# GpSimd queue: how the indirect scatter DMAs into `slots` and `out` are held back (new `turn` tile, `turn_ready` semaphore and `gate_dmas` helper, with the in-loop waits rearranged)

A Trainium2 kernel in raw Bass, reviewed for correctness before it was run.

## The reference

~~~python
import numpy as np
import jax
import jax.numpy as jnp
def _softmax(x, axis=-1):
    return jax.nn.softmax(x, axis=axis)
def _gelu(x):
    return jax.nn.gelu(x, approximate=True)
def _silu(x):
    return jax.nn.silu(x)
def _sigmoid(x):
    return jax.nn.sigmoid(x)
def _layernorm(x, axis=-1, eps=1e-05):
    m = jnp.mean(x, axis=axis, keepdims=True)
    v = jnp.var(x, axis=axis, keepdims=True)
    return (x - m) / jnp.sqrt(v + eps)
def _scatter_add(tgt, idx, src, axis=0):
    return tgt.at[idx].add(src)
def _segment_sum(src, seg, n):
    return jax.ops.segment_sum(src, seg, n)
kernel_name = 'mk_audio_tower_d2_tok_audfeat512_r4_273de5'
def setup_inputs(seed: int=0):
    np.random.seed(seed)
    _w = jnp.asarray
    def _rec_inputs():
        import jax
        import jax.numpy as jnp
        _rk = jax.random.key(seed)
        x = -0.000605797 + 1.00053 * jax.random.normal(jax.random.fold_in(_rk, 1), (32, 250, 64), jnp.float32)
        return x
    x = _rec_inputs()
    def _L0_tok_setup():
        import jax, jax.numpy as jnp
        import numpy as np
        PATCH_SIZES = [4, 8, 16]
        B, S, D, H = (32, 250, 64, 128)
        key = jax.random.key(seed)
        ks = jax.random.split(key, 8)
        inp = {'x': jax.random.normal(ks[0], (B, S, D), dtype=jnp.float32)}
        for i, p in enumerate(PATCH_SIZES):
            fan_in = p * D
            inp[f'W{i}'] = jax.random.normal(ks[1 + 2 * i], (H, fan_in), dtype=jnp.float32) / np.sqrt(fan_in).astype(np.float32)
            inp[f'b{i}'] = jax.random.normal(ks[2 + 2 * i], (H,), dtype=jnp.float32) * 0.01
        inp['pos'] = jax.random.normal(ks[7], (1, 250, H), dtype=jnp.float32)
        return inp
    _L0_tok_all = _L0_tok_setup()
    _L0_tok_in = {k: v for k, v in _L0_tok_all.items() if k in ('W0', 'b0', 'W1', 'b1', 'W2', 'b2', 'pos')}
    del _L0_tok_all
    def _L0_attn_setup():
        import jax, jax.numpy as jnp
        import numpy as np
        DT = 0.01
        DAMP_MIN = 0.0005
        key = jax.random.key(seed)
        ks = jax.random.split(key, 6)
        B_batch, L, Din, N = (4, 1024, 128, 64)
        u = jax.random.normal(ks[0], (B_batch, L, Din), dtype=jnp.float32)
        A_real = jax.random.normal(ks[1], (N,), dtype=jnp.float32) * 0.1 - DAMP_MIN
        A_imag = jax.random.normal(ks[2], (N,), dtype=jnp.float32)
        B_mat = jax.random.normal(ks[3], (N, Din), dtype=jnp.float32) * 0.02
        C_mat = jax.random.normal(ks[4], (Din, N), dtype=jnp.float32) * 0.02
        D_vec = jax.random.normal(ks[5], (Din,), dtype=jnp.float32)
        return {'u': u, 'A_real': A_real, 'A_imag': A_imag, 'B_mat': B_mat, 'C_mat': C_mat, 'D_vec': D_vec}
    _L0_attn_all = _L0_attn_setup()
    _L0_attn_in = {k: v for k, v in _L0_attn_all.items() if k in ('A_real', 'A_imag', 'B_mat', 'C_mat', 'D_vec')}
    del _L0_attn_all
    def _L0_ffn_setup():
        import jax, jax.numpy as jnp
        import numpy as np
        B, S, D, E, O = (256, 64, 128, 16, 128)
        key = jax.random.key(seed)
        k_x, k_wg, k_bg, k_we, k_be = jax.random.split(key, 5)
        scale_g = 1.0 / np.sqrt(D)
        scale_e = 1.0 / np.sqrt(D)
        return {'x': jax.random.normal(k_x, (B, S, D), dtype=jnp.float32), 'Wg': jax.random.uniform(k_wg, (D, E), jnp.float32, -scale_g, scale_g), 'bg': jax.random.uniform(k_bg, (E,), jnp.float32, -scale_g, scale_g), 'We': jax.random.uniform(k_we, (E, D, O), jnp.float32, -scale_e, scale_e), 'be': jax.random.uniform(k_be, (E, O), jnp.float32, -scale_e, scale_e)}
    _L0_ffn_all = _L0_ffn_setup()
    _L0_ffn_in = {k: v for k, v in _L0_ffn_all.items() if k in ('Wg', 'bg', 'We', 'be')}
    del _L0_ffn_all
    def _L1_attn_setup():
        import jax, jax.numpy as jnp
        import numpy as np
        B, S, D = (8, 1024, 128)
        EPS = 1e-06
        def _forward(x_seq, Wq, bq, Wk, bk, Wv, bv, Wa, ba):
            q = jax.nn.relu(jnp.einsum('bsd,ed->bse', x_seq, Wq) + bq)
            k = jax.nn.relu(jnp.einsum('bsd,ed->bse', x_seq, Wk) + bk)
            v = jnp.einsum('bsd,ed->bse', x_seq, Wv) + bv
            a = jax.nn.sigmoid(jnp.einsum('bsd,ed->bse', x_seq, Wa) + ba)
            qs, ks_, vs, as_ = (jnp.swapaxes(t, 0, 1) for t in (q, k, v, a))
            def step(carry, inp):
                s, z = carry
                q_t, k_t, v_t, a_t = inp
                s = a_t[:, :, None] * s + k_t[:, :, None] * v_t[:, None, :]
                z = a_t * z + k_t
                num = jnp.einsum('bi,bij->bj', q_t, s)
                den = jnp.sum(q_t * z, axis=-1, keepdims=True) + EPS
                return ((s, z), num / den)
            s0 = jnp.zeros((x_seq.shape[0], x_seq.shape[2], x_seq.shape[2]), x_seq.dtype)
            z0 = jnp.zeros((x_seq.shape[0], x_seq.shape[2]), x_seq.dtype)
            _, ys = jax.lax.scan(step, (s0, z0), (qs, ks_, vs, as_))
            return jnp.swapaxes(ys, 0, 1)
        key = jax.random.key(seed)
        ks = jax.random.split(key, 9)
        scale = 1.0 / np.sqrt(D)
        inp = {'x_seq': jax.random.normal(ks[0], (B, S, D), dtype=jnp.float32), 'Wq': jax.random.uniform(ks[1], (D, D), jnp.float32, -scale, scale), 'bq': jax.random.uniform(ks[2], (D,), jnp.float32, -scale, scale), 'Wk': jax.random.uniform(ks[3], (D, D), jnp.float32, -scale, scale), 'bk': jax.random.uniform(ks[4], (D,), jnp.float32, -scale, scale), 'Wv': jax.random.uniform(ks[5], (D, D), jnp.float32, -scale, scale), 'bv': jax.random.uniform(ks[6], (D,), jnp.float32, -scale, scale), 'Wa': jax.random.uniform(ks[7], (D, D), jnp.float32, -scale, scale), 'ba': jax.random.uniform(ks[8], (D,), jnp.float32, -scale, scale)}
        return inp
    _L1_attn_all = _L1_attn_setup()
    _L1_attn_in = {k: v for k, v in _L1_attn_all.items() if k in ('Wq', 'bq', 'Wk', 'bk', 'Wv', 'bv', 'Wa', 'ba')}
    del _L1_attn_all
    def _L1_ffn_setup():
        import jax, jax.numpy as jnp
        import numpy as np
        CAPACITY_FACTOR = 1.2
        key = jax.random.key(seed)
        k1, k2, k3 = jax.random.split(key, 3)
        B, S, D, E = (8, 1024, 128, 16)
        x = jax.random.normal(k1, (B, S, D), dtype=jnp.float32)
        switch_w = jax.random.normal(k2, (E, D), dtype=jnp.float32) * 0.02
        switch_b = jnp.zeros((E,), dtype=jnp.float32)
        expert_w = jax.random.normal(k3, (E, D, D), dtype=jnp.float32) * 0.02
        expert_b = jnp.zeros((E, D), dtype=jnp.float32)
        return {'x': x, 'switch_w': switch_w, 'switch_b': switch_b, 'expert_w': expert_w, 'expert_b': expert_b}
    _L1_ffn_all = _L1_ffn_setup()
    _L1_ffn_in = {k: v for k, v in _L1_ffn_all.items() if k in ('switch_w', 'switch_b', 'expert_w', 'expert_b')}
    del _L1_ffn_all
    return {'x': x, 'L0_tok_W0': _L0_tok_in['W0'], 'L0_tok_b0': _L0_tok_in['b0'], 'L0_tok_W1': _L0_tok_in['W1'], 'L0_tok_b1': _L0_tok_in['b1'], 'L0_tok_W2': _L0_tok_in['W2'], 'L0_tok_b2': _L0_tok_in['b2'], 'L0_tok_pos': _L0_tok_in['pos'], 'L0_attn_A_real': _L0_attn_in['A_real'], 'L0_attn_A_imag': _L0_attn_in['A_imag'], 'L0_attn_B_mat': _L0_attn_in['B_mat'], 'L0_attn_C_mat': _L0_attn_in['C_mat'], 'L0_attn_D_vec': _L0_attn_in['D_vec'], 'L0_ffn_Wg': _L0_ffn_in['Wg'], 'L0_ffn_bg': _L0_ffn_in['bg'], 'L0_ffn_We': _L0_ffn_in['We'], 'L0_ffn_be': _L0_ffn_in['be'], 'L1_attn_Wq': _L1_attn_in['Wq'], 'L1_attn_bq': _L1_attn_in['bq'], 'L1_attn_Wk': _L1_attn_in['Wk'], 'L1_attn_bk': _L1_attn_in['bk'], 'L1_attn_Wv': _L1_attn_in['Wv'], 'L1_attn_bv': _L1_attn_in['bv'], 'L1_attn_Wa': _L1_attn_in['Wa'], 'L1_attn_ba': _L1_attn_in['ba'], 'L1_ffn_switch_w': _L1_ffn_in['switch_w'], 'L1_ffn_switch_b': _L1_ffn_in['switch_b'], 'L1_ffn_expert_w': _L1_ffn_in['expert_w'], 'L1_ffn_expert_b': _L1_ffn_in['expert_b']}
def reference(x, L0_tok_W0, L0_tok_b0, L0_tok_W1, L0_tok_b1, L0_tok_W2, L0_tok_b2, L0_tok_pos, L0_attn_A_real, L0_attn_A_imag, L0_attn_B_mat, L0_attn_C_mat, L0_attn_D_vec, L0_ffn_Wg, L0_ffn_bg, L0_ffn_We, L0_ffn_be, L1_attn_Wq, L1_attn_bq, L1_attn_Wk, L1_attn_bk, L1_attn_Wv, L1_attn_bv, L1_attn_Wa, L1_attn_ba, L1_ffn_switch_w, L1_ffn_switch_b, L1_ffn_expert_w, L1_ffn_expert_b):
    import jax
    import jax.numpy as jnp
    def _L0_tok_ref(x, W0, b0, W1, b1, W2, b2, pos):
        import jax, jax.numpy as jnp
        import numpy as np
        PATCH_SIZES = [4, 8, 16]
        B, S, D, H = (32, 250, 64, 128)
        Ws = [W0, W1, W2]
        bs = [b0, b1, b2]
        batch, seq_len, d = x.shape
        min_len = seq_len - max(PATCH_SIZES) + 1
        embs = []
        for p, W, b in zip(PATCH_SIZES, Ws, bs):
            idx = jnp.arange(min_len)[:, None] + jnp.arange(p)[None, :]
            win = x[:, idx, :]
            Wk = W.reshape(-1, p, d)
            embs.append(jnp.einsum('blpd,hpd->blh', win, Wk) + b)
        out = jnp.stack(embs, axis=1).mean(axis=1)
        return out + pos[:, :min_len, :]
    def _L0_attn_ref(u, A_real, A_imag, B_mat, C_mat, D_vec):
        import jax, jax.numpy as jnp
        import numpy as np
        DT = 0.01
        DAMP_MIN = 0.0005
        L = u.shape[1]
        a_real = -jnp.abs(A_real) - DAMP_MIN
        A = jax.lax.complex(a_real, A_imag)
        denom = 1.0 - DT * 0.5 * A
        A_bar = (1.0 + DT * 0.5 * A) / denom
        B_bar = DT * B_mat.astype(jnp.complex64) / denom[:, None]
        k = jnp.arange(L, dtype=jnp.float32)
        A_pow = A_bar[:, None] ** k[None, :]
        v = jnp.einsum('bld,nd->bln', u.astype(jnp.complex64), B_bar)
        n_fft = 2 * L
        v_f = jnp.fft.fft(v, n=n_fft, axis=1)
        k_f = jnp.fft.fft(A_pow.T, n=n_fft, axis=0)
        y = jnp.fft.ifft(v_f * k_f[None, :, :], axis=1)[:, :L, :]
        y_out = jnp.einsum('bln,dn->bld', y, C_mat.astype(jnp.complex64)).real
        return y_out + u * D_vec
    def _L0_ffn_ref(x, Wg, bg, We, be):
        import jax, jax.numpy as jnp
        import numpy as np
        B, S, D, E, O = (256, 64, 128, 16, 128)
        scores = jax.nn.softmax(jnp.mean(x, axis=1) @ Wg + bg, axis=-1)
        idx = jnp.argmax(scores, axis=-1)
        gate = jnp.take_along_axis(scores, idx[:, None], axis=-1)
        W_sel = We[idx]
        b_sel = be[idx]
        y = jnp.einsum('bsd,bdo->bso', x, W_sel) + b_sel[:, None, :]
        return gate[:, :, None] * y
    def _L1_attn_ref(x_seq, Wq, bq, Wk, bk, Wv, bv, Wa, ba):
        import jax, jax.numpy as jnp
        import numpy as np
        B, S, D = (8, 1024, 128)
        EPS = 1e-06
        def _forward(x_seq, Wq, bq, Wk, bk, Wv, bv, Wa, ba):
            q = jax.nn.relu(jnp.einsum('bsd,ed->bse', x_seq, Wq) + bq)
            k = jax.nn.relu(jnp.einsum('bsd,ed->bse', x_seq, Wk) + bk)
            v = jnp.einsum('bsd,ed->bse', x_seq, Wv) + bv
            a = jax.nn.sigmoid(jnp.einsum('bsd,ed->bse', x_seq, Wa) + ba)
            qs, ks_, vs, as_ = (jnp.swapaxes(t, 0, 1) for t in (q, k, v, a))
            def step(carry, inp):
                s, z = carry
                q_t, k_t, v_t, a_t = inp
                s = a_t[:, :, None] * s + k_t[:, :, None] * v_t[:, None, :]
                z = a_t * z + k_t
                num = jnp.einsum('bi,bij->bj', q_t, s)
                den = jnp.sum(q_t * z, axis=-1, keepdims=True) + EPS
                return ((s, z), num / den)
            s0 = jnp.zeros((x_seq.shape[0], x_seq.shape[2], x_seq.shape[2]), x_seq.dtype)
            z0 = jnp.zeros((x_seq.shape[0], x_seq.shape[2]), x_seq.dtype)
            _, ys = jax.lax.scan(step, (s0, z0), (qs, ks_, vs, as_))
            return jnp.swapaxes(ys, 0, 1)
        return _forward(x_seq, Wq, bq, Wk, bk, Wv, bv, Wa, ba)
    def _L1_ffn_ref(x, switch_w, switch_b, expert_w, expert_b):
        import jax, jax.numpy as jnp
        import numpy as np
        CAPACITY_FACTOR = 1.2
        B, S, D = x.shape
        E = switch_w.shape[0]
        N = B * S
        xf = x.reshape(N, D)
        logits = xf @ switch_w.T + switch_b
        probs = jax.nn.softmax(logits, axis=-1)
        route_probs = jnp.max(probs, axis=-1)
        routes = jnp.argmax(probs, axis=-1)
        oh = jax.nn.one_hot(routes, E, dtype=jnp.int32)
        pos = jnp.take_along_axis(jnp.cumsum(oh, axis=0), routes[:, None], axis=1)[:, 0] - 1
        capacity = int(CAPACITY_FACTOR * N / E)
        keep = pos < capacity
        buf = jnp.zeros((E, capacity, D), dtype=xf.dtype).at[routes, pos].set(xf)
        y = jnp.einsum('ecd,efd->ecf', buf, expert_w) + expert_b[:, None, :]
        gathered = y[routes, jnp.minimum(pos, capacity - 1)]
        out = jnp.where(keep[:, None], gathered, xf) * route_probs[:, None]
        return out.reshape(B, S, D)
    h = _L0_tok_ref(x, L0_tok_W0, L0_tok_b0, L0_tok_W1, L0_tok_b1, L0_tok_W2, L0_tok_b2, L0_tok_pos)
    h = h + _L0_attn_ref(_layernorm(h, axis=-1), L0_attn_A_real, L0_attn_A_imag, L0_attn_B_mat, L0_attn_C_mat, L0_attn_D_vec)
    h = h + _L0_ffn_ref(_layernorm(h, axis=-1), L0_ffn_Wg, L0_ffn_bg, L0_ffn_We, L0_ffn_be)
    h = h + _L1_attn_ref(_layernorm(h, axis=-1), L1_attn_Wq, L1_attn_bq, L1_attn_Wk, L1_attn_bk, L1_attn_Wv, L1_attn_bv, L1_attn_Wa, L1_attn_ba)
    h = h + _L1_ffn_ref(_layernorm(h, axis=-1), L1_ffn_switch_w, L1_ffn_switch_b, L1_ffn_expert_w, L1_ffn_expert_b)
    return h
_drawn_inputs = setup_inputs
def setup_inputs(seed=0):
    import zlib
    import numpy as np
    out = dict(_drawn_inputs(seed))
    spreads = {'L1_ffn_switch_b': (0.0, 0.304), 'L1_ffn_expert_b': (0.0, 0.8)}
    factors = {'L0_tok_b0': 8.0,
     'L0_tok_b1': 5.995,
     'L0_tok_b2': 7.855,
     'L0_attn_A_real': 8.0,
     'L0_attn_A_imag': 8.0,
     'L0_attn_B_mat': 8.0,
     'L0_attn_C_mat': 8.0,
     'L0_ffn_be': 23.005,
     'L1_attn_bq': 8.0,
     'L1_attn_bk': 8.0,
     'L1_attn_Wa': 6.32,
     'L1_attn_ba': 47.579,
     'L1_ffn_expert_w': 4.84}
    for name, (base, spread) in spreads.items():
        noise = np.random.default_rng([zlib.crc32(name.encode()), seed]).standard_normal(out[name].shape)
        drawn = base * np.exp(spread * noise) if base else spread * noise
        out[name] = jnp.asarray(drawn.astype(out[name].dtype))
    for name, factor in factors.items():
        out[name] = (out[name] * factor).astype(out[name].dtype)
    return out
~~~

## The kernel before

This version passed the check below.

Parts that the change does not touch are left out, as marked.

~~~python
from contextlib import ExitStack
import concourse.bass as bass
from concourse import mybir
ALU = mybir.AluOpType
ACT = mybir.ActivationFunctionType
AX_X = mybir.AxisListType.X
F32 = mybir.dt.float32
BF16 = mybir.dt.bfloat16
I32 = mybir.dt.int32
P = 128
B = 32
S_IN = 250
D_IN = 64
PATCH = 16
L = S_IN - PATCH + 1
BU = 2
W = BU * L
U = B // BU
NTOK = B * L
TAPS = PATCH // 2
XT = S_IN - 1
N_STATE = 64
E = 16
LN_EPS = 1e-5
ATTN_EPS = 1e-6
TILE = 128
TPB = 2
LP = TPB * TILE
NT = BU * TPB
RT = 94
RM = W // RT
CAP = int(1.2 * NTOK / E)
ET = 113
EM = -(-CAP // ET)
REGION = ET * EM
ROW = 2 * P + 2
NOWHERE = 1.0e6
DT = 0.01
DAMP_MIN = 0.0005
LN_EXP = "natural_log_exp_and_others"
WB_IN = 16 * 9
PADS = 2 * 4 + 2
R_STEPS = 15
LEVELS = [1, 2, 4, 8, 16]
CONSTS = [("ident", P), ("center", P), ("mean", P), ("ones", P), ("upper", P), ("diag32", 32)] + \
    [(f"level{s}", 32) for s in LEVELS] + [("first_wins", E), ("slot_base", E), ("expert_id", E), ("token", RM)]
C_OFF = {}
C_W = 0
for _n, _w in CONSTS:
    C_OFF[_n] = (C_W, C_W + _w)
    C_W += _w
def kernel_body(nc, ins, slots, out):
    ctx = ExitStack()
    with ctx:
        def sb(name, shape, dt=F32):
            return ctx.enter_context(nc.sbuf_tensor(name, shape, dt))
        def pb(name, n=1):
            return ctx.enter_context(nc.psum_tensor(name, [P, n, 512], F32))
        def sem(name):
            return ctx.enter_context(nc.semaphore(name))
        cst = sb("cst", [P, C_W])
        def const(name):
            a, b = C_OFF[name]
            return cst[:, a:b]
        h = sb("h", [P, NTOK])
        u2 = sb("u2", [P, NTOK])
        xin = [sb(f"xin{i}", [P, BU, XT]) for i in range(2)]
        wconv = sb("wconv", [P, TAPS, P])
        wconv1 = sb("wconv1", [P, TAPS // 2, P])
        wconv0 = sb("wconv0", [P, TAPS // 4, P])
        posb = sb("posb", [P, L])
        cols = sb("cols", [P, 16])
        ssm_in = sb("ssm_in", [P, P])
        ssm_out = sb("ssm_out", [P, P])
        tab = sb("tab", [P, 24])
        cosn = sb("cosn", [P, 256])
        sinn = sb("sinn", [P, 256])
        tmpn = sb("tmpn", [P, 256])
        tin = sb("tin", [P, L])
        tout = sb("tout", [P, L])
        decay = sb("decay", [P, BU, L])
        sq = sb("sq", [P, W])
        std = sb("std", [P, W])
        rstd = sb("rstd", [P, W])
        sq2 = sb("sq2", [P, W])
        std2 = sb("std2", [P, W])
        rstd2 = sb("rstd2", [P, W])
        u1 = sb("u1", [P, W])
        vin = sb("vin", [P, W])
        state = sb("state", [P, W])
        msum = sb("msum", [P, B])
        eps = sb("eps", [P, 1])
        wg = sb("wg", [P, E])
        gate_b = sb("gate_b", [B, E])
        be0 = sb("be0", [E, P])
        gs = sb("gs", [B, 8 * E])
        gT = sb("gT", [E, B])
        pick_f = sb("pick_f", [B, 1])
        pick = sb("pick", [1, B], I32)
        gate = sb("gate", [P, B])
        gbias = sb("gbias", [P, B])
        wsel = [sb(f"wsel{i}", [P, BU, P]) for i in range(2)]
        ffn = sb("ffn", [P, W])
        wqkav = sb("wqkav", [P, 4, P])
        bv = sb("bv", [P, P])
        u3 = sb("u3", [P, BU, LP])
        q = [sb(f"q{i}", [P, BU, LP]) for i in range(2)]
        k = [sb(f"k{i}", [P, BU, LP]) for i in range(2)]
        a = [sb(f"a{i}", [P, BU, LP]) for i in range(2)]
        v = [sb(f"v{i}", [P, NT, P + 1]) for i in range(2)]
        qs = sb("qs", [P, BU * LP])
        prod = {n: sb(f"prod{n}", [P, BU * LP // n]) for n in (2, 4, 8, 16, 32, 64)}
        near = sb("near", [P, NT, 32])
        attn = sb("attn", [P, BU, 3, P])
        den = sb("den", [P, BU, TPB])
        rden = sb("rden", [P, BU, TPB])
        mixed = sb("mixed", [P, NT, P])
        h3 = [sb(f"h3_{i}", [P, W]) for i in range(2)]
        u4 = sb("u4", [P, W])
        wswitch = sb("wswitch", [P, E])
        bswitch = sb("bswitch", [RT, E])
        upper_bf = sb("upper_bf", [RT, RT], BF16)
        ones_bf = sb("ones_bf", [RT, RT], BF16)
        r1 = {n: sb(f"r_{n}", [RT, RM, E]) for n in "logit shifted exps first cand rank ranked based".split()}
        onehot = sb("onehot", [RT, RM, E], BF16)
        r0 = {n: sb(f"r0_{n}", [RT, RM]) for n in "top best total prob rank base over slotf tok".split()}
        slot = [sb(f"slot{i}", [RT, RM], I32) for i in range(2)]
        seen = sb("seen", [RT, E])
        pay = [sb(f"pay{i}", [RT, RM, ROW]) for i in range(2)]
        plain = [sb(f"plain{i}", [RT, RM, P]) for i in range(2)]
        empty = sb("empty", [ET, EM, ROW])
        wexp = sb("wexp", [P, E, P])
        bexp = sb("bexp", [ET, E, P])
        rows = [sb(f"rows{i}", [ET, EM, ROW]) for i in range(2)]
        ut = sb("ut", [P, EM, ET])
        res = [sb(f"res{i}", [ET, EM, P]) for i in range(2)]
        where = [sb(f"where{i}", [ET, EM], I32) for i in range(2)]
        pair = [pb(f"pair{i}", 2) for i in range(4)]
        psH, psC, psV, psB, psY, psC2, psV2, psM = [p[:, i, :] for p in pair for i in range(2)]
        bk = [p[:, i, :] for p in pair for i in range(2)]
        near_ps, far_ps, route_ps = pair[1], pair[2], pair[3]
        names = """cst_in weights_in ssm_in_dma conv_w x0 x1 conv_done h0 cen1 sq1 var1 std1 rstd1 u1_ready bu vin_ready
            scan_done state_ready y1 dterm h1 cen2 sq2_ready var2 std2_ready rstd2_ready u2_ready msum_ready
            dve_setup tables eps_ready
            wb_in empty_ready prefilled route_bf pads_ready gate_pe gate_dve gate_act pick_ready
            wsel0 wsel1 ffn_y ffn_done h2 cen3 sq3 var3 ln3 rstd3 u3_ready q_mm k_mm a_mm v_mm q_ready k_ready a_ready v_ready
            qs_ready lv1 lv2 lv4 lv8 lv16 lv32 lv64 lv128 upd masked near_placed far_placed cross_placed
            av den_ready rden_ready mixed_ready mixed_T h3
            cen4 sq4 var4 ln4 rstd4 u4_ready r_dve ranks_read r_shifted exps_ready onehot_ready prob_ready
            u4T hT pay_u pay_h slot_ready plain_ready plain_out0 plain_out1 sent0 sent1
            rows0 rows1 rowsT ut_ready expert_y res_mm res_ready where_ready done0 done1""".split()
        s = {n: sem(n) for n in names}
        def units(eng, body, depth):
            peel = depth + depth % 2
            for u in range(peel):
                body(u, u % 2)
            with eng.Fori(peel // 2, U // 2) as k:
                body(2 * k, 0)
                body(2 * k + 1, 1)
            for u in range(U, U + depth):
                body(u, u % 2)
        def live(u, k=0):
            return not isinstance(u, int) or 0 <= u - k < U
        def need(eng, name, value):
            if not isinstance(value, int) or value > 0:
                eng.wait_ge(s[name], value)
        def dma_slot(eng, name, u, par):
            each = 16 * (RM if name == "sent" else 1)
            eng.wait_ge(s[f"{name}{par}"], u // 2 * each if isinstance(u, int) else (u - par) * (each // 2))
        def seg(t, u):
            return t[:, bass.ds(u * W, W)]
        def two(ap):
            return ap.rearrange("p (b t) -> p b t", b=BU)
        def near_at(n):
            bank, c = (0, n * P) if n < 2 else ((n + 1) % 2, 0)
            return near_ps[:, bank, c:c + P]
        block = ctx.enter_context(nc.Block())
        @block.sync
        def _(sp):
            sp.dma_start(wconv[:, :, :], ins["wconv2"]).then_inc(s["weights_in"], 16)
            sp.dma_start(wconv1[:, :, :], ins["wconv1"]).then_inc(s["weights_in"], 16)
            sp.dma_start(wconv0[:, :, :], ins["wconv0"]).then_inc(s["weights_in"], 16)
            sp.dma_start(cols[:, :], ins["cols"]).then_inc(s["weights_in"], 16)
            sp.dma_start(posb[:, :], ins["pos"]).then_inc(s["weights_in"], 16)
            def load_x(k, par):
                u = 2 * k + par
                need(sp, "conv_done", u - 1)
                sp.dma_start(xin[par][:, :, :], ins["x2"][:, bass.ds(u * BU, BU), :]).then_inc(s[f"x{par}"], 16)
            load_x(0, 0)
            sp.dma_start(cst[:, :], ins["cst"]).then_inc(s["cst_in"], 16)
            load_x(0, 1)
            for dst, name in ((wg, "wg"), (gate_b, "bg"), (be0, "be"), (bv, "bv"), (wswitch, "wswitch"),
                              (bswitch, "bswitch")):
                sp.dma_start(dst[:, :], ins[name]).then_inc(s["wb_in"], 16)
            sp.dma_start(wqkav[:, :, :], ins["wqkav"]).then_inc(s["wb_in"], 16)
            sp.dma_start(wexp[:, :, :], ins["wexp"]).then_inc(s["wb_in"], 16)
            sp.dma_start(bexp[:, :, :], ins["bexp"]).then_inc(s["wb_in"], 16)
            sp.dma_start(ssm_in[:, :], ins["ssm_in"]).then_inc(s["ssm_in_dma"], 16)
            sp.dma_start(ssm_out[:, :], ins["ssm_out"]).then_inc(s["ssm_in_dma"], 16)
            with sp.Fori(1, U // 2) as k:
                load_x(k, 0)
                load_x(k, 1)
            def load_expert(k, par):
                u = 2 * k + par
                need(sp, "ffn_y", u - 1)
                for b in range(BU):
                    e = sp.value_load(pick[0:1, bass.ds(u * BU + b, 1)], min_val=0, max_val=E - 1)
                    sp.dma_start(wsel[par][:, b, :], ins["we"][bass.ds(e, 1), :, :].rearrange("e d o -> (e d) o"))\
                      .then_inc(s[f"wsel{par}"], 16)
            def store_plain(k, par):
                u = 2 * k + par
                need(sp, "plain_ready", u + 1)
                sp.dma_start(out[bass.ds(u * W, W), :].rearrange("(m p) f -> p m f", p=RT), plain[par][:, :, :])\
                  .then_inc(s[f"plain_out{par}"], 16)
            sp.wait_ge(s["pick_ready"], 1)
            load_expert(0, 0)
            load_expert(0, 1)
            with sp.Fori(1, U // 2) as t:
                load_expert(t, 0)
                store_plain(t - 1, 0)
                load_expert(t, 1)
                store_plain(t - 1, 1)
            store_plain(U // 2 - 1, 0)
            store_plain(U // 2 - 1, 1)
            for par in range(2):
                sp.wait_ge(s[f"sent{par}"], 16 * RM * U // 2)
                sp.wait_ge(s[f"plain_out{par}"], 16 * U // 2)
            def load_rows(t, par):
                e = 2 * t + par
                need(sp, "res_ready", e - 1)
                need(sp, "where_ready", e - 1)
                sp.dma_start(rows[par][:, :, :], slots[bass.ds(e * REGION, REGION), :].rearrange("(p m) c -> p m c", m=EM))\
                  .then_inc(s[f"rows{par}"], 16)
            load_rows(0, 0)
            load_rows(0, 1)
            with sp.Fori(1, E // 2) as t:
                load_rows(t, 0)
                load_rows(t, 1)
        @block.gpsimd
        def _(pool):
            pool.memset(empty[:, :, :], 0.0).then_inc(s["empty_ready"], 1)
            pool.wait_ge(s["empty_ready"], 1)
            pool.memset(empty[:, :, ROW - 1:ROW], NOWHERE).then_inc(s["empty_ready"], 1)
            for t in q + k:
                pool.memset(t[:, :, L:LP], 0.0).then_inc(s["pads_ready"], 1)
            for t in a:
                pool.memset(t[:, :, L:LP], 1.0).then_inc(s["pads_ready"], 1)
            for t in v:
                pool.memset(t[:, :, P:P + 1], 1.0).then_inc(s["pads_ready"], 1)
            pool.memset(u3[:, :, L:LP], 0.0).then_inc(s["pads_ready"], 1)
            pool.memset(attn[:, :, :, :], 0.0).then_inc(s["pads_ready"], 1)
            pool.wait_ge(s["pads_ready"], PADS)
            def body(u, par):
                y = u - 2
                if live(y):
                    pool.wait_ge(s["prefilled"], 16 * E)
                    need(pool, "slot_ready", y + 1)
                    need(pool, "plain_ready", y + 1)
                    for m in range(RM):
                        pool.indirect_dma_start(
                            out=slots, out_offset=bass.IndirectOffsetOnAxis(ap=slot[par][:, m:m + 1], axis=0),
                            in_=pay[par][:, m, :], in_offset=None, bounds_check=E * REGION - 1, oob_is_err=False)\
                            .then_inc(s[f"sent{par}"], 16)
            pool.wait_ge(s["prefilled"], 16 * E)
            units(pool, body, 2)
            def scatter(t, par):
                e = 2 * t + par
                pool.wait_ge(s["plain_out0"], 16 * U // 2)
                need(pool, "res_ready", e + 1)
                need(pool, "where_ready", e + 1)
                for m in range(EM):
                    pool.indirect_dma_start(
                        out=out, out_offset=bass.IndirectOffsetOnAxis(ap=where[par][:, m:m + 1], axis=0),
                        in_=res[par][:, m, :], in_offset=None, bounds_check=NTOK - 1, oob_is_err=False)\
                        .then_inc(s[f"done{par}"], 16)
            for par in range(2):
                pool.wait_ge(s[f"plain_out{par}"], 16 * U // 2)
            with pool.Fori(0, E // 2) as t:
                scatter(t, 0)
                scatter(t, 1)
            for par in range(2):
                pool.wait_ge(s[f"done{par}"], 16 * EM * E // 2)
        @block.tensor
        def _(pe):
            pe.wait_ge(s["conv_w"], 1)
            def x_wait(u, par):
                if isinstance(u, int):
                    pe.wait_ge(s[f"x{par}"], 16 * (u // 2 + 1))
                else:
                    pe.wait_ge(s[f"x{par}"], (u - par) * 8 + 16)
            def conv(u, par, a, b):
                for j in range(a, b):
                    mm = pe.matmul(psH[:, 0:W], wconv[:, j, :], xin[par][:, :, 2 * j:2 * j + L],
                                   start=(j == 0), stop=(j == TAPS - 1))
                if b == TAPS:
                    mm.then_inc(s["conv_done"], 1)
            def body(u, par):
                v, y = u - 1, u - 2
                if live(y):
                    need(pe, "state_ready", y + 1)
                    need(pe, "h1", y)
                    pe.matmul(psY[:, 0:W], ssm_out[:, :], state[:, :], start=True, stop=True).then_inc(s["y1"], 1)
                if live(u):
                    x_wait(u, par)
                    need(pe, "h0", u)
                    conv(u, par, 0, 2)
                if live(v):
                    need(pe, "h0", v + 1)
                    need(pe, "u1_ready", v)
                    pe.matmul(psC[:, 0:W], const("center"), seg(h, v), start=True, stop=True).then_inc(s["cen1"], 1)
                if live(y):
                    need(pe, "h1", y + 1)
                    need(pe, "u2_ready", y)
                    pe.matmul(psC2[:, 0:W], const("center"), seg(h, y), start=True, stop=True).then_inc(s["cen2"], 1)
                if live(u):
                    conv(u, par, 2, 4)
                if live(v):
                    need(pe, "sq1", v + 1)
                    need(pe, "std1", v)
                    pe.matmul(psV[:, 0:W], const("mean"), sq[:, :], start=True, stop=True).then_inc(s["var1"], 1)
                if live(y):
                    need(pe, "sq2_ready", y + 1)
                    need(pe, "std2_ready", y)
                    pe.matmul(psV2[:, 0:W], const("mean"), sq2[:, :], start=True, stop=True).then_inc(s["var2"], 1)
                if live(u):
                    conv(u, par, 4, 6)
                if live(v):
                    need(pe, "u1_ready", v + 1)
                    need(pe, "vin_ready", v)
                    pe.matmul(psB[:, 0:W], ssm_in[:, :], u1[:, :], start=True, stop=True).then_inc(s["bu"], 1)
                if live(u):
                    conv(u, par, 6, 8)
            pe.wait_ge(s["cst_in"], 16)
            pe.wait_ge(s["ssm_in_dma"], 32)
            units(pe, body, 2)
            gps = bk[0]
            pe.wait_ge(s["wb_in"], WB_IN)
            pe.wait_ge(s["msum_ready"], U)
            pe.wait_ge(s["h0"], U)
            pe.wait_ge(s["vin_ready"], U)
            pe.wait_ge(s["h1"], U)
            pe.matmul(gps[0:B, 0:E], msum[:, :], wg[:, :], start=True, stop=True).then_inc(s["gate_pe"], 1)
            pe.wait_ge(s["gate_dve"], 2)
            pe.matmul(bk[1][0:E, 0:B], gs[:, 3 * E:4 * E], const("ident")[0:B, 0:B], start=True, stop=True)
            pe.matmul(bk[2][0:1, 0:B], pick_f[:, :], const("ident")[0:B, 0:B], start=True, stop=True)\
              .then_inc(s["gate_pe"], 1)
            pe.wait_ge(s["gate_dve"], 3)
            pe.matmul(bk[3][:, 0:B], const("ones")[0:E, :], gT[:, :], start=True, stop=True)
            pe.matmul(bk[4][:, 0:B], be0[:, :], gT[:, :], start=True, stop=True).then_inc(s["gate_pe"], 1)
            pe.wait_ge(s["gate_dve"], 4)
            pe.wait_ge(s["pads_ready"], PADS)
            pe.wait_ge(s["route_bf"], 2)
            def near_level(n, kk, qq):
                for m in range(NT):
                    for g in range(4):
                        at = m * TILE + 32 * g
                        mm = pe.matmul(near_at(n)[32 * g:32 * g + 32, m * 32:m * 32 + 32],
                                       kk[:, at:at + 32], qq[:, at:at + 32], start=True, stop=True)
                return mm
            def far_level(kk, size):
                for m in range(NT):
                    for at in range(0, TILE, 2 * size):
                        c = m * TILE + at
                        mm = pe.matmul(far_ps[at:at + size, 0, c + size:c + 2 * size], kk[:, c:c + size],
                                       qs[:, c + size:c + 2 * size], start=True, stop=True)
                return mm
            def body(u, par):
                v_, y = u - 1, u - 2
                vp = 1 - par
                kf = k[vp][:, :, :].rearrange("p b t -> p (b t)")
                qf = q[vp][:, :, :].rearrange("p b t -> p (b t)")
                if live(v_):
                    need(pe, "qs_ready", v_ + 1)
                    need(pe, "k_ready", v_ + 1)
                    need(pe, "q_ready", v_ + 1)
                    need(pe, "mixed_ready", v_)
                    near_level(0, kf, qf)
                    near_level(1, kf, qs).then_inc(s["lv1"], 1)
                if live(u):
                    if isinstance(u, int):
                        pe.wait_ge(s[f"wsel{par}"], 32 * (u // 2 + 1))
                    else:
                        pe.wait_ge(s[f"wsel{par}"], (u - par) * 16 + 32)
                    need(pe, "a_ready", u)
                    for b in range(BU):
                        mm = pe.matmul(bk[0][:, b * L:(b + 1) * L], wsel[par][:, b, :],
                                       u2[:, bass.ds(u * W + b * L, L)], start=True, stop=True)
                    mm.then_inc(s["ffn_y"], 1)
                for n, size in enumerate((2, 4, 8, 16)):
                    if live(v_):
                        need(pe, "upd", v_ * 7 + n + 1)
                        if n > 0:
                            need(pe, "masked", v_ * 6 + n + 1)
                        near_level(n + 2, kf, qs).then_inc(s[f"lv{size}"], 1)
                    if size == 2 and live(y):
                        need(pe, "h3", y + 1)
                        need(pe, "plain_ready", y)
                        pe.matmul(bk[6][:, 0:W], const("center"), h3[par][:, :], start=True, stop=True).then_inc(s["cen4"], 1)
                    if size == 4 and live(u):
                        need(pe, "h2", u + 1)
                        need(pe, "v_ready", u)
                        pe.matmul(bk[1][:, 0:W], const("center"), seg(h, u), start=True, stop=True).then_inc(s["cen3"], 1)
                    if size == 8 and live(y):
                        need(pe, "sq4", y + 1)
                        pe.matmul(bk[7][:, 0:W], const("mean"), sq2[:, :], start=True, stop=True).then_inc(s["var4"], 1)
                    if size == 16 and live(u):
                        need(pe, "sq3", u + 1)
                        need(pe, "ffn_done", u + 1)
                        pe.matmul(bk[0][:, 0:W], const("mean"), sq[:, :], start=True, stop=True).then_inc(s["var3"], 1)
                if live(v_):
                    need(pe, "upd", v_ * 7 + 5)
                    need(pe, "h3", v_)
                    far_level(kf, 32).then_inc(s["lv32"], 1)
                if live(y):
                    need(pe, "u4_ready", y + 1)
                    need(pe, "ln4", y + 1)
                    for m in range(RM):
                        mm = pe.matmul(bk[7][0:RT, m * E:(m + 1) * E], u4[:, m * RT:(m + 1) * RT], wswitch[:, :],
                                       start=True, stop=True)
                    for m in range(RM):
                        dst = bk[6][0:RT, m * P:(m + 1) * P] if m < 4 else bk[7][0:RT, 384:512]
                        mm = pe.transpose(dst, u4[:, m * RT:(m + 1) * RT], const("ident"))
                    mm.then_inc(s["u4T"], 1)
                if live(v_):
                    need(pe, "upd", v_ * 7 + 6)
                    far_level(kf, 64).then_inc(s["lv64"], 1)
                if live(u):
                    need(pe, "u3_ready", u + 1)
                    need(pe, "ln3", u + 1)
                    pe.matmul(two(bk[0][:, 0:W]), wqkav[:, 0, :], u3[:, :, 0:L], start=True, stop=True).then_inc(s["q_mm"], 1)
                    pe.matmul(two(bk[1][:, 0:W]), wqkav[:, 1, :], u3[:, :, 0:L], start=True, stop=True).then_inc(s["k_mm"], 1)
                if live(v_):
                    need(pe, "upd", v_ * 7 + 7)
                    for b in range(BU):
                        mm = pe.matmul(far_ps[:, 1, b * P:(b + 1) * P], kf[:, b * LP:b * LP + TILE],
                                       qs[:, b * LP + TILE:(b + 1) * LP], start=True, stop=True)
                    mm.then_inc(s["lv128"], 1)
                if live(u):
                    need(pe, "q_ready", u + 1)
                    pe.matmul(two(bk[0][:, 0:W]), wqkav[:, 2, :], u3[:, :, 0:L], start=True, stop=True).then_inc(s["a_mm"], 1)
                    need(pe, "k_ready", u + 1)
                    for m in range(NT):
                        mm = pe.matmul(bk[1][:, m * P:(m + 1) * P], u3[:, m // TPB, (m % TPB) * TILE:(m % TPB + 1) * TILE],
                                       wqkav[:, 3, :], start=True, stop=True)
                    mm.then_inc(s["v_mm"], 1)
                if live(y):
                    need(pe, "onehot_ready", y + 1)
                    need(pe, "pay_u", y * RM + RM)
                    oh = onehot[:, :, :].rearrange("p m e -> p (m e)")
                    pe.matmul(bk[7][0:RT, 96:96 + RM * E], upper_bf[:, :], oh[:, 0:RM * E], start=True, stop=False,
                              skip_group_check=True)
                    for d in range(1, RM + 1):
                        mm = pe.matmul(bk[7][0:RT, 96 + d * E:96 + (RM + 1) * E], ones_bf[:, :], oh[:, 0:(RM + 1 - d) * E],
                                       start=False, stop=(d == RM), skip_group_check=True)
                    for m in range(RM):
                        dst = bk[6][0:RT, m * P:(m + 1) * P] if m < 4 else bk[7][0:RT, 384:512]
                        mm = pe.transpose(dst, h3[par][:, m * RT:(m + 1) * RT], const("ident"))
                    mm.then_inc(s["hT"], 1)
                if live(v_):
                    need(pe, "near_placed", v_ * 4 + 4)
                    need(pe, "far_placed", v_ * 3 + 3)
                    need(pe, "cross_placed", v_ + 1)
                    need(pe, "v_ready", v_ + 1)
                    for b in range(BU):
                        pe.matmul(near_ps[:, b, 0:P + 1], attn[:, b, 0, :], v[vp][:, b * TPB, :], start=True, stop=True)
                        pe.matmul(near_ps[:, b, P + 1:2 * P + 2], attn[:, b, 1, :], v[vp][:, b * TPB, :],
                                  start=True, stop=False)
                        mm = pe.matmul(near_ps[:, b, P + 1:2 * P + 2], attn[:, b, 2, :], v[vp][:, b * TPB + 1, :],
                                       start=False, stop=True)
                    mm.then_inc(s["av"], 1)
                    need(pe, "mixed_ready", v_ + 1)
# ... lines 472 to 503 left out
        def _(act):
            def body(u, par):
# ... lines 506 to 521 left out
                if live(y):
# ... lines 523 to 527 left out
                    act.activation(rstd2[:, :], std2[:, :], ACT.Exp, scale=-0.5).then_inc(s["rstd2_ready"], 1)
            act.wait_ge(s["empty_ready"], 2)
            for e in range(E):
                act.dma_start(slots[e * REGION:(e + 1) * REGION, :].rearrange("(p m) c -> p m c", m=EM), empty[:, :, :])\
                   .then_inc(s["prefilled"], 16)
            act.wait_ge(s["eps_ready"], 1)
            act.wait_ge(s["tables"], 1)
            act.activation(tab[:, 12:13], tab[:, 11:12], ACT.Sqrt).then_inc(s["tables"], 1)
            act.preload_act_table_set(LN_EXP)
            units(act, body, 2)
            act.wait_ge(s["gate_dve"], 1)
            act.activation(gs[:, 2 * E:3 * E], gs[:, E:2 * E], ACT.Exp).then_inc(s["gate_act"], 1)
            act.wait_ge(s["gate_dve"], 4)
            act.wait_ge(s["pads_ready"], PADS)
            def body(u, par):
                v_, y = u - 1, u - 2
# ... lines 544 to 627 left out
        def _(dve):
# ... lines 629 to 699 left out
            dve.wait_ge(s["cst_in"], 16)
            dve.tensor_copy(upper_bf[:, :], const("upper")[0:RT, 0:RT]).then_inc(s["route_bf"], 1)
            dve.memset(ones_bf[:, :], 1.0).then_inc(s["route_bf"], 1)
            def over_batches(ap):
                return ap.rearrange("p (a t) -> p a t", a=1).to_broadcast([P, BU, L])
# ... lines 705 to 748 left out
            g1 = lambda i: gs[:, 7 * E + i:7 * E + i + 1]
            dve.wait_ge(s["wb_in"], WB_IN)
            dve.wait_ge(s["gate_pe"], 1)
            then(stt(g(0), bk[0][0:B, 0:E], 1.0 / L, gate_b[:, :], ALU.mult, ALU.add))
            then(dve.tensor_reduce(g1(0), g(0), AX_X, ALU.max))
            ts(g(1), g(0), g1(0), None, ALU.subtract).then_inc(s["gate_dve"], 1)
            then(ts(g(4), g(0), g1(0), None, ALU.is_equal))
            then(tt(g(4), g(4), const("first_wins")[0:B, :], ALU.mult))
            then(dve.tensor_reduce(g1(1), g(4), AX_X, ALU.max))
            then(ts(g(4), g(4), g1(1), None, ALU.is_equal))
            dve.wait_ge(s["gate_act"], 1)
            then(dve.tensor_reduce(g1(2), g(2), AX_X, ALU.add))
            then(dve.reciprocal(g1(3), g1(2)))
            then(ts(g(3), g(4), g1(3), None, ALU.mult))
            then(tt(g(5), g(4), const("expert_id")[0:B, :], ALU.mult))
            dve.tensor_reduce(pick_f[:, :], g(5), AX_X, ALU.add).then_inc(s["gate_dve"], 1)
            dve.wait_ge(s["gate_pe"], 2)
            dve.tensor_copy(pick[:, :], bk[2][0:1, 0:B]).then_inc(s["pick_ready"], 1)
            dve.tensor_copy(gT[:, :], bk[1][0:E, 0:B]).then_inc(s["gate_dve"], 1)
            dve.wait_ge(s["gate_pe"], 3)
            then(dve.tensor_copy(gate[:, :], bk[3][:, 0:B]))
            dve.tensor_copy(gbias[:, :], bk[4][:, 0:B]).then_inc(s["gate_dve"], 1)
            then(dve.memset(seen[:, :], 0.0))
            then(dve.tensor_copy(r0["tok"][:, :], const("token")[0:RT, :]))
            dve.wait_ge(s["gate_dve"], 4)
            dve.wait_ge(s["pads_ready"], PADS)
            def halves(ap, size):
                x = ap.rearrange("p (n two c) -> p n two c", two=2, c=size)
# ... lines 777 to 943 left out
def kernel(**inputs):
# ... lines 945 to 959 left out
    arrays = {
# ... lines 961 to 963 left out
        "wg": i["L0_ffn_Wg"], "bg": np.tile(i["L0_ffn_bg"], (B, 1)), "be": i["L0_ffn_be"], "we": i["L0_ffn_We"],
        "bv": np.tile(i["L1_attn_bv"], (P, 1)),
        "wqkav": np.ascontiguousarray(np.stack([i[f"L1_attn_W{n}"].T for n in "qkav"], axis=1)),
        "wswitch": np.ascontiguousarray(i["L1_ffn_switch_w"].T), "bswitch": np.tile(i["L1_ffn_switch_b"], (RT, 1)),
        "wexp": np.ascontiguousarray(i["L1_ffn_expert_w"].transpose(2, 0, 1)),
        "bexp": np.tile(i["L1_ffn_expert_b"][None], (ET, 1, 1)),
# ... lines 970 to 974 left out
    for name, a in arrays.items():
        sent[f"in_{name}"] = a
        args[name] = nc.dram_tensor(f"in_{name}", a.shape, _mybir.dt.from_np(a.dtype), kind="ExternalInput").ap()
    slots = nc.dram_tensor("slots", (E * REGION, ROW), F32, kind="Internal").ap()
    out = nc.dram_tensor("out_0", (NTOK, P), F32, kind="ExternalOutput").ap()
# ... lines 980 to 982 left out
def constants():
# ... lines 984 to 988 left out
    parts = {
        "ident": eye, "center": eye - 1.0 / P, "mean": np.full((P, P), 1.0 / P), "ones": np.ones((P, P)),
        "upper": (p[:, None] <= p[None, :]), "diag32": j == t,
        "first_wins": np.tile(E - np.arange(E), (P, 1)), "slot_base": np.tile(np.arange(E) * REGION, (P, 1)), "expert_id": np.tile(np.arange(E), (P, 1)),
# ... lines 993 to 998 left out
~~~

## The change

Each batch of indirect DMAs on the GpSimd queue should be preceded by a small compute instruction of the same engine, so that the last wait in front of the batch sits before that instruction and not directly before a DMA. `gate_dmas(n)` waits for the previous turn, adds two zeros in a two-element tile and raises `turn_ready`, once per unit and once per expert. The waits on `prefilled` and `plain_out0` that were repeated on every trip are dropped, because both are already taken once before their loops.

~~~diff
--- before.py
+++ after.py
@@ -127,8 +127,9 @@
         slot = [sb(f"slot{i}", [RT, RM], I32) for i in range(2)]
         seen = sb("seen", [RT, E])
         pay = [sb(f"pay{i}", [RT, RM, ROW]) for i in range(2)]
         plain = [sb(f"plain{i}", [RT, RM, P]) for i in range(2)]
+        turn = sb("turn", [1, 2])
         empty = sb("empty", [ET, EM, ROW])
         wexp = sb("wexp", [P, E, P])
         bexp = sb("bexp", [ET, E, P])
         rows = [sb(f"rows{i}", [ET, EM, ROW]) for i in range(2)]
@@ -141,9 +142,9 @@
         near_ps, far_ps, route_ps = pair[1], pair[2], pair[3]
         names = """cst_in weights_in ssm_in_dma conv_w x0 x1 conv_done h0 cen1 sq1 var1 std1 rstd1 u1_ready bu vin_ready
             scan_done state_ready y1 dterm h1 cen2 sq2_ready var2 std2_ready rstd2_ready u2_ready msum_ready
             dve_setup tables eps_ready
-            wb_in empty_ready prefilled route_bf pads_ready gate_pe gate_dve gate_act pick_ready
+            wb_in empty_ready turn_ready prefilled route_bf pads_ready gate_pe gate_dve gate_act pick_ready
             wsel0 wsel1 ffn_y ffn_done h2 cen3 sq3 var3 ln3 rstd3 u3_ready q_mm k_mm a_mm v_mm q_ready k_ready a_ready v_ready
             qs_ready lv1 lv2 lv4 lv8 lv16 lv32 lv64 lv128 upd masked near_placed far_placed cross_placed
             av den_ready rden_ready mixed_ready mixed_T h3
             cen4 sq4 var4 ln4 rstd4 u4_ready r_dve ranks_read r_shifted exps_ready onehot_ready prob_ready
@@ -249,14 +250,19 @@
                 pool.memset(t[:, :, P:P + 1], 1.0).then_inc(s["pads_ready"], 1)
             pool.memset(u3[:, :, L:LP], 0.0).then_inc(s["pads_ready"], 1)
             pool.memset(attn[:, :, :, :], 0.0).then_inc(s["pads_ready"], 1)
             pool.wait_ge(s["pads_ready"], PADS)
+            pool.memset(turn[:, :], 0.0).then_inc(s["turn_ready"], 1)
+            pool.wait_ge(s["turn_ready"], 1)
+            def gate_dmas(n):
+                need(pool, "turn_ready", n + 1)
+                pool.tensor_tensor(turn[:, 0:1], turn[:, 1:2], turn[:, 1:2], ALU.add).then_inc(s["turn_ready"], 1)
             def body(u, par):
                 y = u - 2
                 if live(y):
-                    pool.wait_ge(s["prefilled"], 16 * E)
                     need(pool, "slot_ready", y + 1)
                     need(pool, "plain_ready", y + 1)
+                    gate_dmas(y)
                     for m in range(RM):
                         pool.indirect_dma_start(
                             out=slots, out_offset=bass.IndirectOffsetOnAxis(ap=slot[par][:, m:m + 1], axis=0),
                             in_=pay[par][:, m, :], in_offset=None, bounds_check=E * REGION - 1, oob_is_err=False)\
@@ -264,11 +270,11 @@
             pool.wait_ge(s["prefilled"], 16 * E)
             units(pool, body, 2)
             def scatter(t, par):
                 e = 2 * t + par
-                pool.wait_ge(s["plain_out0"], 16 * U // 2)
                 need(pool, "res_ready", e + 1)
                 need(pool, "where_ready", e + 1)
+                gate_dmas(U + e)
                 for m in range(EM):
                     pool.indirect_dma_start(
                         out=out, out_offset=bass.IndirectOffsetOnAxis(ap=where[par][:, m:m + 1], axis=0),
                         in_=res[par][:, m, :], in_offset=None, bounds_check=NTOK - 1, oob_is_err=False)\
~~~

## The check

The check is the build for the chip, then a run in the instruction-level simulator with its race detector on. The run must end, and the outputs must be finite and agree with the reference within bounds. The ways it can end:

A. it passes
B. a data race: two accesses to the same memory (SBUF, PSUM or DRAM) that nothing orders, a PSUM bank conflict among them
C. a semaphore race: a wait that different increments can meet, or an increment or clear that is not ordered with a wait and can change what the wait sees
D. deadlock or hang: instructions wait on each other for ever, whether the build finds the cycle, the simulator stops, or the run times out
E. NaN or inf turns up in an output or on the way
F. wrong values: finite, but they differ from the reference by more than the check allows
G. a read of memory that was never written or still holds another tile's data, or an access out of bounds
H. the build refuses the kernel: no space, an operand or instruction that the hardware rules do not allow, or a check of the builder such as low-precision accumulation
I. the chip stops the program with an error

## The review, before the run

**Ordering of the scatter into `slots`.** The prefill writes come from the ScalarE queue, 16 DMAs of 16 increments each, so `prefilled` ends at 256. The wait inside `body` is gone, but `pool.wait_ge(s["prefilled"], 16 * E)` still stands directly before `units(pool, body, 2)`. Sixteen full increments are the only way to reach 256. The semaphore never falls, and every later DMA follows that wait on the same queue. The removed wait was redundant.

**Ordering of the scatter into `out`.** `scatter` loses its wait on `plain_out0`. The loop `for par in range(2): pool.wait_ge(s[f"plain_out{par}"], 16 * U // 2)` remains before the `Fori`. It covers both parities with 128 increments each, which is all eight stores of each. The plain stores are therefore complete before the first expert row is written.

**Source and index buffers of the DMAs.** `slot[par]` and `pay[par]` are still covered by `slot_ready` and `plain_ready` at `y + 1`. `res[par]` and `where[par]` are still covered by `res_ready` and `where_ready` at `e + 1`. These waits come before `gate_dmas` in program order.

This is the place that deserves the least trust, because nothing waits for the `tensor_tensor` before the DMAs are issued. If the last wait were carried by the compute instruction and a DMA could pass it, only the wait on `turn_ready` would be passed. That wait protects `turn` alone, and no DMA touches `turn`. The data waits are earlier instructions on the queue. The release of these buffers (`sent0/1`, `done0/1`) is unchanged.

**Counts of `turn_ready`.**
- The memset raises it to 1, and `pool.wait_ge(s["turn_ready"], 1)` sees that.
- `units` with depth 2 peels u = 0 and 1, where y is negative and no turn is taken.
- The `Fori(1, 8)` then gives y = 0 to 13, and the tail gives y = 14 and 15.
- Turn n waits for n + 1 and leaves n + 2, so y = 15 waits for 16 and leaves 17.
- `gate_dmas(U + e)` starts at a wait for 17 and runs to 32 at e = 15, leaving 33.

No turn is skipped or repeated. Only GpSimd increments this semaphore, and each increment waits for the one before it. No wait can therefore be met by a different increment, and no wait is out of reach. The final 33 is not waited for, which is harmless because `turn` is not used again.

**The `turn` tile.** The memset writes both elements before any read, so nothing unwritten is read. Element 1 is only read afterwards. Element 0 is rewritten each turn, and successive writes are ordered by the wait for n + 1. All accesses are on partition 0, hence on one Q7 core, and a semaphore separates them as well. The Trainium skill page "GPSIMD Engine Reference" asks for such a wait only between different cores.

**Build.** The operands are fp32 SBUF of shape [1, 1], both inputs start in the same partition, and no PSUM is involved. The tile adds 8 bytes per partition to about 201,100 bytes, by a sum over the `sb` calls. About 212,990 are usable under the skill page "SBUF — State Buffer". Semaphores go from 111 to 112, against the 256 on the core, of which some are reserved. `U + e` needs a loop value added on the right of an integer. The code already multiplies that way in `2 * t`, so the addition very likely works.

**Deadlock.** GpSimd newly waits only for its own completed instruction, which depends on no other engine.

**Numerics.** No value that reaches the output is touched. The added sum is 0 + 0.

Chances: A 86%, B 4%, C 3%, D 2%, E 0.5%, F 1%, G 0.5%, H 2.5%, I 0.5%.

Forecast: A

## The result

The version passed the check.

## An earlier try

An earlier version of this change failed with a data race:

~~~text
RaceCondition: Single-core race (core 0)
WRITE(turn) without proper synchronization with prior op WRITE(turn) which is Pool instruction #19, but this WRITE is only synchronized with Pool instructions through #17.
Prior Instruction I-347 :  PL TensorTensor wait:S[plain_ready]>=R[Pool_tmp_343] out=[dt.float32@turn_set:[[2, 1], [1, 1]]] in=[dt.float32@turn_set+1:[[2, 1], [1, 1]], dt.float32@turn_set+1:[[2, 1], [1, 1]]] op=AluOpType.add 
Current Instruction I-365 :  PL TensorTensor wait:S[plain_ready]>=R[Pool_tmp_341] out=[dt.float32@turn_set:[[2, 1], [1, 1]]] in=[dt.float32@turn_set+1:[[2, 1], [1, 1]], dt.float32@turn_set+1:[[2, 1], [1, 1]]] op=AluOpType.add 
~~~

From that version to this one:

~~~diff
--- before.py
+++ after.py
@@ -247,38 +247,39 @@
             for t in a:
                 pool.memset(t[:, :, L:LP], 1.0).then_inc(s["pads_ready"], 1)
             for t in v:
                 pool.memset(t[:, :, P:P + 1], 1.0).then_inc(s["pads_ready"], 1)
             pool.memset(u3[:, :, L:LP], 0.0).then_inc(s["pads_ready"], 1)
             pool.memset(attn[:, :, :, :], 0.0).then_inc(s["pads_ready"], 1)
             pool.wait_ge(s["pads_ready"], PADS)
             pool.memset(turn[:, :], 0.0).then_inc(s["turn_ready"], 1)
             pool.wait_ge(s["turn_ready"], 1)
-            def gate_dmas():
-                pool.tensor_tensor(turn[:, 0:1], turn[:, 1:2], turn[:, 1:2], ALU.add)
+            def gate_dmas(n):
+                need(pool, "turn_ready", n + 1)
+                pool.tensor_tensor(turn[:, 0:1], turn[:, 1:2], turn[:, 1:2], ALU.add).then_inc(s["turn_ready"], 1)
             def body(u, par):
                 y = u - 2
                 if live(y):
                     need(pool, "slot_ready", y + 1)
                     need(pool, "plain_ready", y + 1)
-                    gate_dmas()
+                    gate_dmas(y)
                     for m in range(RM):
                         pool.indirect_dma_start(
                             out=slots, out_offset=bass.IndirectOffsetOnAxis(ap=slot[par][:, m:m + 1], axis=0),
                             in_=pay[par][:, m, :], in_offset=None, bounds_check=E * REGION - 1, oob_is_err=False)\
                             .then_inc(s[f"sent{par}"], 16)
             pool.wait_ge(s["prefilled"], 16 * E)
             units(pool, body, 2)
             def scatter(t, par):
                 e = 2 * t + par
                 need(pool, "res_ready", e + 1)
                 need(pool, "where_ready", e + 1)
-                gate_dmas()
+                gate_dmas(U + e)
                 for m in range(EM):
                     pool.indirect_dma_start(
                         out=out, out_offset=bass.IndirectOffsetOnAxis(ap=where[par][:, m:m + 1], axis=0),
                         in_=res[par][:, m, :], in_offset=None, bounds_check=NTOK - 1, oob_is_err=False)\
                         .then_inc(s[f"done{par}"], 16)
             for par in range(2):
                 pool.wait_ge(s[f"plain_out{par}"], 16 * U // 2)
             with pool.Fori(0, E // 2) as t:
                 scatter(t, 0)
~~~

## Which parts matter

Each of these was run through the same check:

- the change without its part at lines 256 to 259 (from `pool.wait_ge(s["prefilled"], 16 * E)`) of the kernel before: deadlocked ("DeadlockException: Deadlock detected! / simulate(): machine quiescent with 6 timeline(s) still parked — deadlock: /   core 0 I-2006: parked on SemWait { wait: SyncWait { sync_type: semaphore, id: 204, ant_name: Some("rowsT"), wait_mode: sem_ge_reg, wait_value: None, wait_reg: Some("Activation_tmp_2003") }, receive_overhead_ns: 4 }")
- the change without its part at lines 268 to 271 (from `pool.wait_ge(s["plain_out0"], 16 * U // 2)`) of the kernel before: passed the check

## Why

**Successive writes of `turn[:, 0:1]`.** This is the place the runs decide. Every call of `gate_dmas` writes the same element from the same engine. In this version `need(pool, "turn_ready", n + 1)` stands before the add, and the add itself carries `.then_inc(s["turn_ready"], 1)`. Turn n therefore starts only after turn n − 1 has completed.

The earlier try had neither the wait nor the increment. It failed with "WRITE(turn) without proper synchronization with prior op WRITE(turn) which is Pool instruction #19, but this WRITE is only synchronized with Pool instructions through #17." Both instructions are Pool TensorTensors on one element. Program order on one engine was thus not enough for the race detector, even within one partition. The only differences between the failing and the passing text are the wait, the increment and the argument `n`.

**Counts.** The memset leaves `turn_ready` at 1. `units` peels u = 0 and 1, where y is negative. `Fori(1, 8)` gives y = 0 to 13, and the tail gives 14 and 15. Turn y waits for y + 1 and leaves y + 2, so the unit loop ends at 17. `gate_dmas(U + e)` first waits for 16 + 0 + 1 = 17 and ends at 33.

The run that leaves out the hunk in `body` confirms how tightly the two loops are joined:
- With no turn taken in `body`, the value stays at 1 after the memset.
- In the Pool program the wait for 17 in the first `scatter` comes first. The only remaining increments are the adds after that wait and on later trips, so Pool waits for increments that only its own later instructions could give.
- The run deadlocked. The printed message names an Activation instruction parked on `rowsT`, one of six parked timelines. The chain from Pool to that wait runs through lines left out, so the Pool wait is found by counting and not read from the message.

Two slips would break the count:
- `gate_dmas(e)` in `scatter` would wait for at most 16 while the value is already at least 16, which the turn y = 15 waited for. Nothing would then order an add after the one before it, as in the earlier try (not run).
- A wait for `n + 2` would stop the first turn, which would wait for its own increment (not run).

**The dropped `prefilled` wait.** `pool.wait_ge(s["prefilled"], 16 * E)` still stands before `units(pool, body, 2)`. The ScalarE queue gives 16 DMAs of 16 increments, so 256 means that all have landed. The full version passed with the outer wait alone. The left-out run says nothing here, because it deadlocked over `turn_ready`.

**The dropped `plain_out0` wait.** The loop over both parities before `pool.Fori(0, E // 2)` waits for 128 on each, which covers all eight stores of each. The run that puts the inner wait back and takes the turn out of `scatter` passed, and so did the full version. So this check passes without the inner wait when the turn is there, and without the turn in `scatter` when the inner wait is there; leaving out both was not run.

**Data of the DMAs.** `slot_ready`, `plain_ready`, `res_ready` and `where_ready` are still waited for before `gate_dmas`, as before the change. The earlier try's message shows a wait attached to the compute instruction: "PL TensorTensor wait:S[plain_ready]>=R[Pool_tmp_343]".

**Not settled.** The kernel before the change passed without any turn, so no run shows that the turn protects a DMA from passing a wait. The earlier try's report names `turn` and does not say whether a DMA could pass a wait that sits on the add. Where each wait ends up in this version's instructions is not printed.

## On a chip

Whether a compute instruction in front of the indirect DMAs changes anything about when the GpSimd queue issues them on silicon is open; nothing shown measures it. For the `turn` tile, the skill page "GPSIMD Engine Reference" says that an instruction completes only when its writes have drained into SBUF, so a wait on `turn_ready` should order the writes on a chip too.

## The review in hindsight

The forecast was right, and the deciding step was the count: "Turn n waits for n + 1 and leaves n + 2, so y = 15 waits for 16 and leaves 17", joined to `scatter` starting at 17. The run without the turns in `body` deadlocked, as that count says it must, though its printed message does not show where Pool is parked. The review also named the ordering that matters: "successive writes are ordered by the wait for n + 1".

One emphasis was off. The review put least trust in the missing order between the add and the DMAs. It played down the wait on `turn_ready`, saying that all accesses are on one Q7 core and that the skill page asks for a wait only between different cores. The earlier try shows that the check demands this wait on one engine and one partition, so it carries the pass and is no extra. The doubt about `U + e` building is closed by the run.

## What to carry to other kernels

When a scratch tile is added only to carry a wait, check its own write-after-write order too: the race detector refused two unsynchronised writes of one element by one GpSimd instruction stream. When one running semaphore count spans two loops, work out the value at the hand-over; leaving the increments out of the first loop puts the second loop's first wait out of reach, and that run deadlocked. Before a repeated wait is dropped from a loop, find the wait ahead of the loop that already demands the final value.
